# A change to a kernel

A Trainium2 kernel in raw Bass. Each change is traced through the code before it is run; then its result is given, and at the end why.

## The inputs

From the reference program:

~~~python
kernel_name = 'mk_gnn_ffn_d1_gnn_r8_9b7e7c'
~~~

The reference program's inputs, by name, type and shape:

~~~text
x: float32 [1250, 768]
src: int32 [21250]
dst: int32 [21250]
L0_gnn_W1: float32 [1024, 768]
L0_gnn_att_src1: float32 [8, 128]
L0_gnn_att_dst1: float32 [8, 128]
L0_gnn_b1: float32 [1024]
L0_gnn_W2: float32 [768, 1024]
L0_gnn_att_src2: float32 [1, 768]
L0_gnn_att_dst2: float32 [1, 768]
L0_gnn_b2: float32 [768]
L0_ffn_fc1_w: float32 [384, 768]
L0_ffn_fc1_b: float32 [384]
L0_ffn_fc2_w: float32 [768, 384]
L0_ffn_fc2_b: float32 [768]
L0_ffn_gate_pair: float32 [6, 2, 768]
L0_ffn_atom_in_w: float32 [5, 384, 768]
L0_ffn_atom_in_b: float32 [5, 384]
L0_ffn_atom_out_w: float32 [5, 768, 384]
L0_ffn_atom_out_b: float32 [5, 768]
L0_ffn_balance_bias: float32 [6, 2]
~~~

## The kernel

This version passes the check below. Parts that the changes do not touch are left out, as marked.

~~~python
from contextlib import ExitStack
import concourse.bass as bass
from concourse import mybir
F32 = mybir.dt.float32
F32R = mybir.dt.float32r
F16 = mybir.dt.float16
I32 = mybir.dt.int32
ACT = mybir.ActivationFunctionType
ALU = mybir.AluOpType
RMAX = bass.bass_isa.ReduceOp.max
N, D = 1250, 768
H, C = 8, 128
HC = H * C
FH = 384
NE = 21250
NP = 125
NT = N // NP
NG = NT // 2
GW = 2 * NP
CE = 125
NCH = NE // CE
NS = NCH // 2
SUB = 5
NW = NT * SUB
WD = N // NW
TRIP = 3
NTRIP = (NS + TRIP - 1) // TRIP
COLS = 2 * (NS + TRIP * NTRIP)
CLOSE = 16
KD, KC, KF = D // 128, HC // 128, FH // 128
HALF = D // 2
NCLS, NATOM = 6, 5
TOK = 32
QW = D // 4
UNIT0, PIECE = 256, 128
UNITS = [range(0, 8), range(8, NATOM * KF)]
SLOPE = 0.2
EPS = 1e-16
LN_EPS = 1e-5
NORM_EPS = 1e-12
FLOOR = -1e29
FIRST = 8 * NP
TBANK = [0, 1, 6, 7, 0]
TFREE = [0, -3, -2, -1, 1]
ATOM_SRC = [(0, 3), (0, 4), (1, 3), (1, 4), (2, 3), (2, 4)]
def ds(start, size):
    return bass.ds(start, size)
def alone(engine):
    engine.nop(nofuse=True)
def freed(engine, semaphore, value):
    if not (isinstance(value, int) and value <= 0):
        engine.wait_ge(semaphore, value)
def at(hh, k, lag):
    kk = k - lag
    return (kk // NG) % 2, kk % NG, 2 * NG * hh + kk, 2 * hh + kk // NG
def down_bank(i, j):
    return 2 if (i, j) == (NG - 1, 1) else 6
def gnn_ffn_kernel(nc, x, src_cols, dst_cols, dst_rows, W1, W1T, as1T, ad1T, b1c, W2, W2T, as2T, ad2T,
                   b2, fc1T, fc1b, fc2T, fc2b, gate_pair, atom_inT, atom_inb, atom_outT, atom_outb,
                   balance, out):
    h1_d = nc.dram_tensor("h1_scratch", (N, HC), F32).ap()
    row_d = nc.dram_tensor("src_logit_rows", (H, 2, N), F32).ap()
    lc_d = nc.dram_tensor("log_count_scratch", (N, N), F32).ap()
    ctx = ExitStack()
    with ctx:
        def sb(name, shape, dt=F32, where=ctx):
            return where.enter_context(nc.sbuf_tensor(name, shape, dt))
        def sem(name):
            return ctx.enter_context(nc.semaphore(name))
        ident = sb("ident", [128, 128])
# ... lines 71 to 73 left out
        attz = sb("attz", [C, H, 2 * H])
        watt1 = sb("watt1", [128, KD, 2 * H])
# ... lines 76 to 84 left out
        w1n_sb = sb("w1n_sb", [C, H, D], F32, w_ctx)
# ... lines 86 to 90 left out
        atom_w = [sb(f"atom_w{i}", [128, KD * FH], F32, w_ctx) for i in range(2)]
# ... lines 92 to 108 left out
        wrow1 = sb("wrow1", [2 * H, D], F32, early)
# ... lines 110 to 136 left out
        LC = sb("LC", [NP, NT, N])
        p1 = ExitStack()
# ... lines 139 to 147 left out
        var = [sb(f"var{p}", [NP, 1], F32, p1) for p in range(2)]
        rstd = [sb(f"rstd{p}", [NP, 1], F32, p1) for p in range(2)]
        nmr = [sb(f"nmr{p}", [NP, 1], F32, p1) for p in range(2)]
        pad1 = sb("pad1", [128, 150], F32, p1)
        xin = [sb(f"xin{p}", [NP, D], F32, p1) for p in range(2)]
        xn = [sb(f"xn{p}", [NP, D], F32, p1) for p in range(2)]
        w1_hi = sb("w1_hi", [128, KD, HC], F32R, p1)
        whole = ExitStack()
        w1_sb = sb("w1_sb", [128, KD, HC], F32, whole)
        whole.close()
        w1_lo = sb("w1_lo", [128, KD, HC], F32R, p1)
        xT_hi = [sb(f"xT_hi{p}", [128, KD, NP], F32R, p1) for p in range(2)]
        whole = ExitStack()
        xT = [sb(f"xT{p}", [128, KD, NP], F32, whole) for p in range(2)]
        whole.close()
        xT_lo = [sb(f"xT_lo{p}", [128, KD, NP], F32R, p1) for p in range(2)]
        h1st = [sb(f"h1st{p}", [NP, HC], F32, p1) for p in range(2)]
        rows1 = sb("rows1", [H, 2, N], F32, p1)
        tile_rows = [sb(f"tile_rows{p}", [2 * H, NP], F32, p1) for p in range(2)]
        p1.close()
        p3 = ExitStack()
        hT = sb("hT", [C, H, N], F32, p3)
        asb = [sb("asb0", [NP, 2, N], F32, p3), None]
        L = [sb(f"L{r}", [NP, N], F32, p3) for r in range(4)]
        asb[1] = sb("asb1", [NP, 2, N], F32, p3)
        nadh = [sb(f"nadh{q}", [NP, NT], F32, p3) for q in range(2)]
        mx = [sb(f"mx{q}", [NP, NT], F32, p3) for q in range(2)]
        nm = [sb(f"nm{q}", [NP, NT], F32, p3) for q in range(2)]
        den = [sb(f"den{q}", [NP, NT], F32, p3) for q in range(2)]
        dn = [sb(f"dn{q}", [NP, NT], F32, p3) for q in range(2)]
        rden = [sb(f"rden{q}", [NP, NT], F32, p3) for q in range(2)]
        h1s = [sb(f"h1s{q}", [NP, NT, C], F32, p3) for q in range(2)]
        PT = [sb(f"PT{s}", [NP, NT, GW], F32, p3) for s in range(2)]
        tmp = [sb(f"tmp{i}", [C, GW], F32, p3) for i in range(2)]
        rdb = [sb(f"rdb{i}", [C, GW], F32, p3) for i in range(2)]
        wrow2 = sb("wrow2", [2, HC], F32, p3)
        p3.close()
        p4 = ExitStack()
        x2f = [sb(f"x2f{j}", [NP, D], F32, p4) for j in range(2)]
        y5 = [sb(f"y5_{j}", [NP, D], F32, p4) for j in range(2)]
        ost = [sb(f"ost{j}", [NP, D], F32, p4) for j in range(2)]
        yT = sb("yT", [128, KD, 2, NP], F32, p4)
        gT = sb("gT", [128, KF, GW], F32, p4)
        atom_w.append(sb("atom_w2", [128, KD * FH], F32, p4))
        b2_sb = sb("b2_sb", [NP, D], F32, p4)
        pad4 = sb("pad4", [128, 90], F32, p4)
        w2_ctx = ExitStack()
        w2_hi = sb("w2_hi", [128, KC, D + 2], F32R, w2_ctx)
        w2_ctx.close()
# ... lines 197 to 211 left out
        as2c = [sb(f"as2c{p}", [NP, 1], F32, p4) for p in range(2)]
# ... lines 213 to 230 left out
        dots = sb("dots", [NCLS, 2], F32, p4)
        lg = [sb(f"lg{i}", [NCLS, 2], F32, p4) for i in range(4)]
        g1 = [sb(f"g1_{i}", [NCLS, 1], F32, p4) for i in range(6)]
        fc2b_sb = sb("fc2b_sb", [NP, D], F32, p4)
        bo = sb("bo", [NCLS, 2, D], F32, p4)
        p4.close()
        bank = [ctx.enter_context(nc.psum_tensor(f"bank{b}", [128, 512], F32)) for b in range(8)]
        consts_made = sem("consts_made")
        att1_in, att_in, w1n_in, w1_in, w2n_in, w2_in = (sem(n) for n in ("att1_in", "att_in", "w1n_in", "w1_in", "w2n_in", "w2_in"))
        ffn_in, bias_in, edges_in = sem("ffn_in"), sem("bias_in"), sem("edges_in")
        attz_set = sem("attz_set")
        wattp, watt_done = sem("wattp"), sem("watt_done")
        x_in = [sem(f"x_in{p}") for p in range(2)]
        stat_step, rstd_ready, xn_ready, xt_full, xT_ready = (
            sem(n) for n in ("stat_step", "rstd_ready", "xn_ready", "xt_full", "xT_ready"))
        logit_full, logit_rows, column_full, logit_done, h1_full, h1_out = (
            sem(n) for n in ("logit_full", "logit_rows", "column_full", "logit_done", "h1_full", "h1_out"))
        h1_stored = [sem(f"h1_stored{p}") for p in range(2)]
        rows_stored = sem("rows_stored")
# ... lines 250 to 254 left out
        cnt_full, ln_done, lc_done = (sem(n) for n in ("cnt_full", "ln_done", "lc_done"))
        lc_in = [sem(f"lc_in{t}") for t in range(NT)]
        lc_stored = [sem(f"lc_stored{p}") for p in range(2)]
        nmr_ready, asb_first, asb_last, table_in = sem("nmr_ready"), sem("asb_first"), sem("asb_last"), sem("table_in")
        head_in = [sem(f"head_in{q}") for q in range(2)]
        asb_in = [sem(f"asb_in{q}") for q in range(2)]
        nadh_done, stt_done, max_done, nm_ready = (sem(n) for n in ("nadh_done", "stt_done", "max_done", "nm_ready"))
        exp_done, tb_full, tb_evac, agg_done = (sem(n) for n in ("exp_done", "tb_full", "tb_evac", "agg_done"))
# ... lines 263 to 265 left out
        row_full, row_out = sem("row_full"), sem("row_out")
# ... lines 267 to 286 left out
        w1_hi_done, w1_lo_done, xT_lo_done = sem("w1_hi_done"), sem("w1_lo_done"), sem("xT_lo_done")
# ... lines 288 to 290 left out
        def _(sp):
            def load_x(t):
                sp.dma_start(xin[t % 2][:, :], x[t * NP:(t + 1) * NP, :]).then_inc(x_in[t % 2], 16)
            def load_next_x(t):
                sp.wait_ge(xn_ready, t - 1)
                load_x(t)
            def store_lc(t):
                sp.wait_ge(lc_done, t + 1)
                flat = lc_d.rearrange("n m -> (n m)")[t * NP * N:(t + 1) * NP * N]
                sp.dma_start(flat.rearrange("(w p r) -> p w r", w=SUB, p=NP),
                             LCw[t % 2][:, :].rearrange("p (w r) -> p w r", w=SUB)).then_inc(lc_stored[t % 2], 16)
            def load_lc(t):
                sp.wait_ge(lc_stored[t % 2], 16 * (t // 2 + 1))
                sp.dma_start(LC[:, t, :], lc_d[t * NP:(t + 1) * NP, :]).then_inc(lc_in[t], 16)
            def load_w2n(k):
                sp.dma_start(w2n_sb[:, k, :], W2[k * 128:(k + 1) * 128, :]).then_inc(w2n_in, 16)
# ... lines 307 to 316 left out
            sp.dma_start(b1_sb[:, :], b1c).then_inc(bias_in, 16)
            sp.dma_start(fc1b_sb[:, :], fc1b).then_inc(bias_in, 16)
            load_next_x(3)
            sp.wait_ge(wattp, 1)
            load_next_x(4)
            store_lc(0)
            for i in range(1, 8):
                store_lc(i)
                load_lc(i - 1)
                if i + 4 < NT:
                    load_next_x(i + 4)
                if i <= KD:
                    load_w2n(i - 1)
            def load_features(q, h):
                sp.dma_start(h1s[q][:, :, :], h1_d[:, ds(h * C, C)].rearrange("(s p) c -> p s c", p=NP)
                             ).then_inc(head_in[q], 16)
            def load_logits(q, h):
                row = row_d[ds(h, 1), :, :].rearrange("a b n -> a (b n)")
                sp.dma_start(asb[q][:, :, :].rearrange("p b n -> p (b n)"), row.to_broadcast([NP, 2 * N])
                             ).then_inc(asb_in[q], 16)
            store_lc(8)
            load_lc(7)
            sp.wait_ge(rows_stored, 16)
            sp.wait_ge(xt_full, NT)
            sp.dma_start(asb[0][:, :, 0:FIRST], row_d[0:1, :, 0:FIRST].to_broadcast([NP, 2, FIRST])
                         ).then_inc(asb_first, 16)
            store_lc(9)
            load_lc(8)
            for p in range(2):
                sp.wait_ge(h1_stored[p], 16 * NG)
            load_features(0, 0)
            load_lc(9)
            sp.wait_ge(rows_stored, 32)
            load_logits(1, 1)
            load_features(1, 1)
            with sp.Fori(0, H // 2 - 1) as hh:
                for q in range(2):
# ... lines 354 to 419 left out
        def _(pool):
# ... lines 421 to 454 left out
            pool.wait_ge(logit_rows, NT)
            pool.wait_ge(rows_stored, 16)
            pool.dma_start(row_d[:, :, FIRST:N], rows1[:, :, FIRST:N]).then_inc(rows_stored, 16)
            pool.wait_ge(rows_stored, 32)
            pool.wait_ge(xt_full, NT)
            pool.dma_start(asb[0][:, :, FIRST:N], row_d[0:1, :, FIRST:N].to_broadcast([NP, 2, N - FIRST])
                           ).then_inc(asb_last, 16)
            def load_x5(i, j):
                t = 2 * i + j
                pool.dma_start(x5[j][:, :], x[t * NP:(t + 1) * NP, :]).then_inc(x5_in[j], 16)
# ... lines 465 to 489 left out
        @block.scalar
        def _(act):
            act.wait_ge(edges_in, 48)
            act.dma_start(w1n_sb[:, :, :], W1.rearrange("(h c) d -> c h d", c=C)).then_inc(w1n_in, 16)
            act.dma_start(w1_sb[:, :, :], W1T.rearrange("(k p) n -> p k n", p=128)).then_inc(w1_in, 16)
            def normalise(t):
                p = t % 2
                act.wait_ge(nmr_ready, t + 1)
                freed(act, xt_full, t - 1)
                act.activation(xn[p][:, :], xin[p][:, :], ACT.Identity, bias=nmr[p][:, 0:1],
                               scale=rstd[p][:, 0:1]).then_inc(xn_ready, 1)
            def rows_turned(t):
                p = t % 2
                act.wait_ge(xt_full, t + 1)
                freed(act, h1_full, t - 1)
                act.copy(xT[p][:, 0:4, :], bank[3][:, 0:4 * NP].rearrange("p (k n) -> p k n", k=4))
                act.copy(xT[p][:, 4:6, :], bank[4][:, 0:2 * NP].rearrange("p (k n) -> p k n", k=2))
                act.copy(xT_hi[p][:, 0:4, :], bank[3][:, 0:4 * NP].rearrange("p (k n) -> p k n", k=4))
                act.copy(xT_hi[p][:, 4:6, :], bank[4][:, 0:2 * NP].rearrange("p (k n) -> p k n", k=2)
                         ).then_inc(xT_ready, 1)
            def log_counts(t):
                act.wait_ge(cnt_full, t + 1)
                freed(act, lc_stored[t % 2], 16 * (t // 2))
                for b in range(3):
                    c0, c1 = b * 2 * GW, min((b + 1) * 2 * GW, SUB * GW)
                    last = act.activation(LCw[t % 2][:, c0:c1], bank[b][0:NP, 0:c1 - c0], ACT.Ln,
                                          bias=tiny[:, 0:1], scale=2.0)
                last.then_inc(ln_done, 1)
            def features_out(t):
                act.wait_ge(h1_full, t + 1)
                freed(act, h1_stored[t % 2], 16 * (t // 2))
                for half in range(2):
                    c = act.copy(h1st[t % 2][:, half * 512:(half + 1) * 512], bank[6 + half][0:NP, :])
                c.then_inc(h1_out, 1)
            def store_h1(t):
                act.wait_ge(h1_out, t + 1)
                act.dma_start(h1_d[t * NP:(t + 1) * NP, :], h1st[t % 2][:, :]).then_inc(h1_stored[t % 2], 16)
            act.wait_ge(consts_made, 4)
            act.activation(nmr[0][:, :], tiny[:, :], ACT.Ln, bias=tiny[:, 0:1], scale=2.0).then_inc(table_in, 1)
            normalise(0)
            rows_turned(0)
            normalise(1)
            rows_turned(1)
            log_counts(0)
            act.wait_ge(w1_in, 16)
            for k in range(KD):
                act.copy(w1_hi[:, k, :], w1_sb[:, k, :]).then_inc(w1_hi_done, 1)
            normalise(2)
            log_counts(1)
            for i in range(1, NT):
                features_out(i - 1)
                if i + 1 < NT:
                    log_counts(i + 1)
                store_h1(i - 1)
# ... lines 544 to 585 left out
            def relu(hh, k, first=False, last=False):
# ... lines 587 to 589 left out
                q, g, n, h = at(hh, k, lag)
                if first and k == lag:
                    act.wait_ge(bias_in, 16 * 2)
                    for p in range(2):
                        act.wait_ge(lc_stored[p], 16 * NG)
                act.wait_ge(mul_done, n + 1)
                act.activation(hT[:, ds(h, 1), g * GW:(g + 1) * GW].rearrange("c h n -> c (h n)"),
                               tmp[(k - lag) % 2][:, :], ACT.Relu, bias=b1_sb[:, ds(h, 1)], scale=1.0
                               ).then_inc(relu_done, 1)
            def step(hh, k, **at_end):
                evac(hh, k, **at_end)
                rdb_copy(hh, k, **at_end)
                if not (at_end.get("first") and k == 0):
                    exp(hh, k, **at_end)
                relu(hh, k, **at_end)
# ... lines 605 to 624 left out
            def tile_of_hT(p, i):
                freed(act, h2_full, 2 * i + (p - 1))
                act.copy(h1Tt_hi[p][:, :, :], hT[:, :, ds((2 * i + p) * NP, NP)]).then_inc(tile_ready, 1)
            def h2_out(p, i):
                act.wait_ge(h2_full, 2 * i + (p + 1))
                act.copy(h2[:, ds(2 * i + p, 1), 0:HALF].rearrange("p t n -> p (t n)"),
                         bank[2 * p][0:NP, 0:HALF]).then_inc(h2a_done, 1)
# ... lines 632 to 700 left out
        def _(pe):
            def spans_turned():
                pe.wait_ge(consts_made, 2)
                pe.wait_ge(span_step, 5)
                pe.transpose(bank[7][0:2 * NW, 0:NS], vv[:, :], ident[0:NS, 0:NS]).then_inc(span_turned, 1)
                pe.wait_ge(span_step, 6)
                pe.transpose(bank[7][0:1, 128:128 + 2 * NW], vm[:, :], ident[0:2 * NW, 0:2 * NW]
                             ).then_inc(span_turned, 1)
            def count_edges(t):
                trips = pe.value_load(plan[0:1, NT + t:NT + t + 1], min_val=1, max_val=32 * NT * NTRIP + 31)
                count = (trips & 31).with_bounds(min_val=1, max_val=NTRIP)
                before = (trips >> 5).with_bounds(min_val=0, max_val=NT * NTRIP)
                freed(pe, ln_done, t)
                if t == NT - 1:
                    pe.wait_ge(ln_done, NT - 1)
                for b, width in enumerate((2 * GW, 2 * GW, GW)):
                    pe.matmul(bank[b][0:NP, 0:width], zeros16[:, 0:NP],
                              iota2[:, :, :].rearrange("p r j -> p (r j)")[:, 0:width],
                              start=True, stop=False, skip_group_check=True)
                with pe.Fori(0, count) as c:
                    for w in range(SUB):
                        pe.wait_ge(hot_ready[w], before + c + 1)
                        for q in range(TRIP):
                            for j in range(2):
                                mm = pe.matmul(bank[w // 2][0:NP, (w % 2) * GW:(w % 2 + 1) * GW], hotk[w][:, q, :, j],
                                               hotr[w][:, q, :, j], start=False, stop=False, skip_group_check=True)
                        mm.then_inc(hot_used[w], 1)
                for b in range(3):
                    mm = pe.matmul(bank[b][0:NP, 0:CLOSE], zeros16[:, 0:NP],
                                   iota2[:, :, :].rearrange("p r j -> p (r j)")[:, 0:CLOSE],
                                   start=False, stop=True, skip_group_check=True)
                mm.then_inc(cnt_full, 1)
            def turn(t):
                pe.wait_ge(xn_ready, t + 1)
                freed(pe, xT_ready, t)
                for k in range(KD):
                    b, c = (3, k) if k < 4 else (4, k - 4)
                    mm = pe.transpose(bank[b][:, c * NP:(c + 1) * NP], xn[t % 2][:, k * 128:(k + 1) * 128],
                                      ident[0:NP, 0:NP])
                mm.then_inc(xt_full, 1)
            def logit_products(t):
                pe.wait_ge(xT_ready, t + 1)
                freed(pe, logit_done, t)
                for k in range(KD):
                    mm = pe.matmul(bank[5][0:2 * H, 0:NP], watt1[:, k, :], xT[t % 2][:, k, :],
                                   start=(k == 0), stop=(k == KD - 1))
                mm.then_inc(logit_full, 1)
            def logit_columns(t):
                pe.wait_ge(logit_rows, t + 1)
                alone(pe)
                pe.transpose(bank[5][0:NP, 128:128 + 2 * H], tile_rows[t % 2][:, :], ident[0:2 * H, 0:2 * H]
                             ).then_inc(column_full, 1)
            def products(t):
                freed(pe, h1_out, t)
                for part, (rows, weights) in enumerate(((xT_hi, w1_hi), (xT_hi, w1_lo), (xT_lo, w1_hi))):
                    if part == 2:
                        pe.wait_ge(xT_lo_done, t + 1)
                    for half in range(2):
                        for k in range(KD):
                            if t == 0 and half == 0 and part < 2:
                                pe.wait_ge((w1_hi_done, w1_lo_done)[part], k + 1)
                            mm = pe.matmul(bank[6 + half][0:NP, :], rows[t % 2][:, k, :],
                                           weights[:, k, half * 512:(half + 1) * 512],
                                           start=(part == 0 and k == 0), stop=(part == 2 and k == KD - 1))
                    if part == 1:
                        logit_columns(t)
                mm.then_inc(h1_full, 1)
            spans_turned()
            turn(0)
            pe.wait_ge(consts_made, 14)
            pe.wait_ge(plan_ready, 1)
            count_edges(0)
            turn(1)
            pe.wait_ge(w1n_in, 16)
            pe.wait_ge(attz_set, 3)
            for h in range(H):
                for c in range(4):
                    mm = pe.matmul(bank[6][32 * c:32 * c + 2 * H, 0:QW], attz[:, h, :], w1n_sb[:, h, c * QW:(c + 1) * QW],
                                   start=(h == 0), stop=(h == H - 1))
            mm.then_inc(wattp, 1)
            count_edges(1)
            pe.wait_ge(watt_done, 1)
            for k in range(KD):
                mm = pe.transpose(bank[5][:, 2 * H * k:2 * H * (k + 1)], wrow1[:, k * 128:(k + 1) * 128],
                                  ident[0:2 * H, 0:2 * H])
            mm.then_inc(wattp, 1)
            pe.wait_ge(watt_done, 2)
            for i in range(NT):
                logit_products(i)
                if 1 <= i < NT - 1:
                    turn(i + 1)
                products(i)
                if i + 2 < NT:
# ... lines 794 to 802 left out
            def turn_bank(hh, k, b, first=False, last=False):
                lag = 1
                if (first and k < lag) or (last and k - lag >= 2 * NG):
                    return
                q, g, n, h = at(hh, k, lag)
                if b == 0:
                    pe.wait_ge(exp_done, n + 1)
                if not (first and k == lag and b < 4):
                    pe.wait_ge(tb_evac, NG * n + TFREE[b])
                for s in range(2):
                    for j in range(2):
                        mm = pe.transpose(bank[TBANK[b]][0:NP, (2 * s + j) * NP:(2 * s + j + 1) * NP],
                                          L[(2 * (k - lag) + j) % 4][:, (2 * b + s) * NP:(2 * b + s + 1) * NP],
                                          ident[0:NP, 0:NP])
                mm.then_inc(tb_full, 1)
            def aggregate(hh, k, b, first=False, last=False):
                lag = 2
                if (first and k < lag) or (last and k - lag >= 2 * NG):
                    return
                q, g, n, h = at(hh, k, lag)
                if b == 0:
                    pe.wait_ge(tb_evac, NG * n + NG)
                    if g == 0:
                        pe.wait_ge(head_in[q], 16 * (hh + 1))
                    if not (first and k - lag < 2):
                        pe.wait_ge(mul_done, n + -1)
                for s in range(2 * b, 2 * b + 2):
                    mm = pe.matmul(bank[2 + (k - lag) % 2][:, 0:GW], h1s[q][:, s, :], PT[(k - lag) % 2][:, s, :],
                                   start=(s == 0), stop=(s == NT - 1))
                if b == 4:
                    mm.then_inc(agg_done, 1)
            def spread(hh, k, first=False, last=False):
# ... lines 835 to 840 left out
                    pe.wait_ge(rdb_ready, n + -1)
                for j in range(2):
                    t = 2 * g + j
                    mm = pe.matmul(bank[4 + (k - lag) % 2][:, j * NP:(j + 1) * NP],
                                   rden[q][:, t:t + 1].to_broadcast([NP, C]), ident[0:NP, 0:NP],
                                   start=True, stop=True)
                mm.then_inc(rdb_full, 1)
            def step(hh, k, **at_end):
                for b in range(4):
                    turn_bank(hh, k, b, **at_end)
                spread(hh, k, **at_end)
                aggregate(hh, k, 0, **at_end)
                turn_bank(hh, k, 4, **at_end)
                for b in range(1, 5):
                    aggregate(hh, k, b, **at_end)
            pe.wait_ge(h1_out, NT)
            pe.wait_ge(ln_done, NT)
            for k in range(2 * NG):
                if k == 2:
# ... lines 860 to 875 left out
            def second_features(p, i):
                pe.wait_ge(tile_ready, 2 * i + (p + 1))
                freed(pe, h2a_done, 2 * i + (p - 1))
                freed(pe, h2b_done, 2 * i + (p - 1))
                for part, (rows, weights, split) in enumerate(((h1Tt_hi, w2_hi, w2_hi_done), (h1Tt_hi, w2_lo, w2_lo_done),
                                                               (h1Tt_lo, w2_hi, None))):
                    if part == 2:
                        pe.wait_ge(tile_lo_done, 2 * i + (p + 1))
                    for k in range(KC):
                        if part < 2 and p == 0 and isinstance(i, int) and i == 0:
                            pe.wait_ge(split, k + 1)
                        for b, (c0, w) in enumerate(((0, HALF), (HALF, HALF + 2))):
                            mm = pe.matmul(bank[2 * p + b][0:NP, 0:w], rows[p][:, k, :], weights[:, k, c0:c0 + w],
                                           start=(part == 0 and k == 0), stop=(part == 2 and k == KC - 1))
                mm.then_inc(h2_full, 1)
            def spread_logits(p, i):
                pe.wait_ge(h2b_done, 2 * i + (p + 1))
                freed(pe, row_out, 2 * i + (p - 1))
                pe.matmul(bank[4 + p][0:NP, 0:NP], as2c[p][:, 0:1].to_broadcast([NP, NP]), ident[0:NP, 0:NP],
                          start=True, stop=True).then_inc(row_full, 1)
            second_features(0, 0)
            second_features(1, 0)
            spread_logits(0, 0)
# ... lines 899 to 1040 left out
        def _(dve):
            def statistics(t):
                p = t % 2
                dve.wait_ge(x_in[p], 16 * (t // 2 + 1))
                for b in range(2):
                    s = dve.bn_stats(stats[p][:, b, :], xin[p][:, b * HALF:(b + 1) * HALF])
                s.then_inc(stat_step, 1)
                dve.wait_ge(stat_step, 3 * t + 1)
                freed(dve, nmr_ready, t - 1)
                alone(dve)
                dve.bn_aggr(mv[p][:, :], stats[p][:, :, :]).then_inc(stat_step, 1)
                dve.wait_ge(stat_step, 3 * t + 2)
                dve.tensor_scalar(var[p][:, :], mv[p][:, 1:2], LN_EPS, None, ALU.add).then_inc(stat_step, 1)
# ... lines 1054 to 1092 left out
            def then(ins):
                planned[0] += 1
                ins.then_inc(plan_step, 1)
                dve.wait_ge(plan_step, planned[0])
# ... lines 1097 to 1116 left out
            dve.tensor_copy(plan[:, :], packed[:, :]).then_inc(plan_ready, 1)
            def local_rows(t):
                dve.tensor_scalar(g16[t % 2][:, :], gcol[:, :], -float(t * SUB * NP), None, ALU.add).then_inc(g16_set, 1)
            def one_hots(t):
                starts = dve.value_load(plan[0:1, t:t + 1], min_val=0, max_val=(NS << 15) - 1)
                trips = dve.value_load(plan[0:1, NT + t:NT + t + 1], min_val=1, max_val=32 * NT * NTRIP + 31)
                start = (starts >> 15).with_bounds(min_val=0, max_val=NS - 1)
                count = (trips & 31).with_bounds(min_val=1, max_val=NTRIP)
                before = (trips >> 5).with_bounds(min_val=0, max_val=NT * NTRIP)
                dve.wait_ge(g16_set, t + 1)
                with dve.Fori(0, count) as c:
                    for w in range(SUB):
                        away = ((starts >> (3 * w)) & 7).with_bounds(min_val=0, max_val=7)
                        pair = (start + away + TRIP * c).with_bounds(min_val=0, max_val=COLS // 2 - TRIP)
                        dve.wait_ge(hot_used[w], before + c + 1)
                        dve.tensor_tensor(hotr[w][:, :, :, :],
                                          iota2[:, 0:GW, :].unsqueeze(1).to_broadcast([CE, TRIP, GW, 2]),
                                          r16[:, ds(2 * pair, 2 * TRIP)].rearrange("p (q j) -> p q j", j=2)
                                          .unsqueeze(2).to_broadcast([CE, TRIP, GW, 2]), ALU.is_equal)
                        dve.tensor_tensor(hotk[w][:, :, :, :],
                                          iota2[:, w * NP:(w + 1) * NP, :].unsqueeze(1).to_broadcast([CE, TRIP, NP, 2]),
                                          g16[t % 2][:, ds(2 * pair, 2 * TRIP)].rearrange("p (q j) -> p q j", j=2)
                                          .unsqueeze(2).to_broadcast([CE, TRIP, NP, 2]), ALU.is_equal
                                          ).then_inc(hot_ready[w], 1)
                if t + 1 < NT:
                    local_rows(t + 1)
            def mend(t):
                dve.wait_ge(ln_done, t + 1)
                v = LCw[t % 2][:, :]
                dve.scalar_tensor_tensor(v, v, 1e30, v, ALU.mult, ALU.min).then_inc(lc_done, 1)
            def logits_out(t):
                p = t % 2
                dve.wait_ge(logit_full, t + 1)
                freed(dve, column_full, t - 1)
                dve.tensor_copy(tile_rows[p][:, :], bank[5][0:2 * H, 0:NP])
                dve.tensor_copy(rows1[:, 0, t * NP:(t + 1) * NP], bank[5][0:H, 0:NP])
                dve.tensor_scalar(rows1[:, 1, t * NP:(t + 1) * NP], bank[5][0:H, 0:NP], SLOPE, None, ALU.mult
                                  ).then_inc(logit_rows, 1)
                dve.tensor_tensor(xT_lo[p][:, :, :], xT[p][:, :, :], xT_hi[p][:, :, :].bitcast(F32), ALU.subtract
                                  ).then_inc(xT_lo_done, 1)
            def logit_columns_out(t):
                dve.wait_ge(column_full, t + 1)
                dve.tensor_scalar(nad1[:, :, t], bank[5][0:NP, 128 + H:128 + 2 * H], SLOPE - 1.0, None, ALU.mult
                                  ).then_inc(logit_done, 1)
            def wrow2_out():
                dve.wait_ge(wattp, 3)
                for p in range(2):
                    dve.wait_ge(h1_stored[p], 16 * NG)
                dve.wait_ge(rows_stored, 32)
                for c in range(4):
                    r = dve.tensor_copy(wrow2[:, c * 256:(c + 1) * 256], bank[4][32 * c:32 * c + 2, 0:256])
                r.then_inc(watt_done, 1)
            def watt2_out():
                dve.wait_ge(wattp, 4)
# ... lines 1171 to 1182 left out
            local_rows(0)
            dve.wait_ge(plan_ready, 1)
            dve.wait_ge(consts_made, 14)
            one_hots(0)
            statistics(2)
            one_hots(1)
            for k in range(KD):
                dve.wait_ge(w1_hi_done, k + 1)
                dve.tensor_tensor(w1_lo[:, k, :], w1_sb[:, k, :], w1_hi[:, k, :].bitcast(F32), ALU.subtract
                                  ).then_inc(w1_lo_done, 1)
                if k == 1:
                    dve.wait_ge(wattp, 1)
                    for c in range(4):
                        r = dve.tensor_copy(wrow1[:, c * QW:(c + 1) * QW], bank[6][32 * c:32 * c + 2 * H, 0:QW])
                    r.then_inc(watt_done, 1)
                if k == 4:
                    dve.wait_ge(wattp, 2)
                    dve.tensor_copy(watt1[:, :, :], bank[5][:, 0:2 * H * KD].rearrange("p (k c) -> p k c", k=KD)
                                    ).then_inc(watt_done, 1)
            mend(0)
            for i in range(NT):
                logits_out(i)
                if i + 3 < NT:
                    statistics(i + 3)
                if i + 2 < NT:
                    one_hots(i + 2)
                logit_columns_out(i)
                if i + 1 < NT:
                    mend(i + 1)
            dve.wait_ge(logit_done, NT)
            dve.wait_ge(h1_full, NT)
            def logits(hh, k, first=False, last=False):
                if last:
                    return
# ... lines 1217 to 1226 left out
                for j in range(2):
                    r, t = (2 * k + j) % 4, 2 * g + j
                    if not (first and k < 2):
                        dve.wait_ge(tb_full, NG * n + -NG)
                    dve.scalar_tensor_tensor(L[r][:, :], asb[q][:, 1, :], nadh[q][:, t:t + 1], asb[q][:, 0, :],
                                             ALU.add, ALU.max).then_inc(stt_done, 1)
                for j in range(2):
                    r, t = (2 * k + j) % 4, 2 * g + j
# ... lines 1235 to 1265 left out
            def step(hh, k, **at_end):
                logits(hh, k, **at_end)
                reciprocals(hh, k, **at_end)
                multiply(hh, k, **at_end)
# ... lines 1270 to 1303 left out
            def tile_row(p, i):
                row_of(bank[4 + p], 2 * i + p, (2 * i + p) * NP, NP)
# ... lines 1306 to 1469 left out
def kernel(**inputs):
# ... lines 1471 to 1503 left out
    for name, value in fed.items():
        value = np.ascontiguousarray(value)
        arrays[f"in_{name}"] = value
        args.append(nc.dram_tensor(f"in_{name}", value.shape, mybir.dt.from_np(value.dtype), kind="ExternalInput").ap())
    out = nc.dram_tensor("out_0", (N, D), F32, kind="ExternalOutput").ap()
# ... lines 1509 to 1512 left out
~~~

## The check

Each version is built for the chip and then run in the instruction-level simulator with its race detector on. The run must end, and the outputs must be finite and agree with the reference within bounds. A version can fail by a data race, a semaphore race, a deadlock, NaN or inf, wrong values, a read of memory that it has not written, or a refusal by the build. The simulator fills memory that was never written with NaN and refuses most reads of bytes that still belong to an earlier tile.

## Change 1, to the kernel above

~~~diff
--- before.py
+++ after.py
@@ -148,7 +148,6 @@
         var = [sb(f"var{p}", [NP, 1], F32, p1) for p in range(2)]
         rstd = [sb(f"rstd{p}", [NP, 1], F32, p1) for p in range(2)]
         nmr = [sb(f"nmr{p}", [NP, 1], F32, p1) for p in range(2)]
-        pad1 = sb("pad1", [128, 150], F32, p1)
         xin = [sb(f"xin{p}", [NP, D], F32, p1) for p in range(2)]
         xn = [sb(f"xn{p}", [NP, D], F32, p1) for p in range(2)]
         w1_hi = sb("w1_hi", [128, KD, HC], F32R, p1)
@@ -166,31 +165,23 @@
         tile_rows = [sb(f"tile_rows{p}", [2 * H, NP], F32, p1) for p in range(2)]
         p1.close()
         p3 = ExitStack()
-        hT = sb("hT", [C, H, N], F32, p3)
         asb = [sb("asb0", [NP, 2, N], F32, p3), None]
         L = [sb(f"L{r}", [NP, N], F32, p3) for r in range(4)]
         asb[1] = sb("asb1", [NP, 2, N], F32, p3)
+        h1s = [sb(f"h1s{q}", [NP, NT, C], F32, p3) for q in range(2)]
         nadh = [sb(f"nadh{q}", [NP, NT], F32, p3) for q in range(2)]
         mx = [sb(f"mx{q}", [NP, NT], F32, p3) for q in range(2)]
         nm = [sb(f"nm{q}", [NP, NT], F32, p3) for q in range(2)]
         den = [sb(f"den{q}", [NP, NT], F32, p3) for q in range(2)]
         dn = [sb(f"dn{q}", [NP, NT], F32, p3) for q in range(2)]
         rden = [sb(f"rden{q}", [NP, NT], F32, p3) for q in range(2)]
-        h1s = [sb(f"h1s{q}", [NP, NT, C], F32, p3) for q in range(2)]
-        PT = [sb(f"PT{s}", [NP, NT, GW], F32, p3) for s in range(2)]
         tmp = [sb(f"tmp{i}", [C, GW], F32, p3) for i in range(2)]
         rdb = [sb(f"rdb{i}", [C, GW], F32, p3) for i in range(2)]
         wrow2 = sb("wrow2", [2, HC], F32, p3)
+        PT = [sb(f"PT{s}", [NP, NT, GW], F32, p3) for s in range(2)]
+        hT = sb("hT", [C, H, N], F32, p3)
         p3.close()
         p4 = ExitStack()
-        x2f = [sb(f"x2f{j}", [NP, D], F32, p4) for j in range(2)]
-        y5 = [sb(f"y5_{j}", [NP, D], F32, p4) for j in range(2)]
-        ost = [sb(f"ost{j}", [NP, D], F32, p4) for j in range(2)]
-        yT = sb("yT", [128, KD, 2, NP], F32, p4)
-        gT = sb("gT", [128, KF, GW], F32, p4)
-        atom_w.append(sb("atom_w2", [128, KD * FH], F32, p4))
-        b2_sb = sb("b2_sb", [NP, D], F32, p4)
-        pad4 = sb("pad4", [128, 90], F32, p4)
         w2_ctx = ExitStack()
         w2_hi = sb("w2_hi", [128, KC, D + 2], F32R, w2_ctx)
         w2_ctx.close()
@@ -231,6 +222,14 @@
         dots = sb("dots", [NCLS, 2], F32, p4)
         lg = [sb(f"lg{i}", [NCLS, 2], F32, p4) for i in range(4)]
         g1 = [sb(f"g1_{i}", [NCLS, 1], F32, p4) for i in range(6)]
+        pad4 = sb("pad4", [128, 104], F32, p4)
+        x2f = [sb(f"x2f{j}", [NP, D], F32, p4) for j in range(2)]
+        y5 = [sb(f"y5_{j}", [NP, D], F32, p4) for j in range(2)]
+        ost = [sb(f"ost{j}", [NP, D], F32, p4) for j in range(2)]
+        yT = sb("yT", [128, KD, 2, NP], F32, p4)
+        gT = sb("gT", [128, KF, GW], F32, p4)
+        atom_w.append(sb("atom_w2", [128, KD * FH], F32, p4))
+        b2_sb = sb("b2_sb", [NP, D], F32, p4)
         fc2b_sb = sb("fc2b_sb", [NP, D], F32, p4)
         bo = sb("bo", [NCLS, 2, D], F32, p4)
         p4.close()
@@ -256,6 +255,7 @@
         lc_in = [sem(f"lc_in{t}") for t in range(NT)]
         lc_stored = [sem(f"lc_stored{p}") for p in range(2)]
         nmr_ready, asb_first, asb_last, table_in = sem("nmr_ready"), sem("asb_first"), sem("asb_last"), sem("table_in")
+        head_first = sem("head_first")
         head_in = [sem(f"head_in{q}") for q in range(2)]
         asb_in = [sem(f"asb_in{q}") for q in range(2)]
         nadh_done, stt_done, max_done, nm_ready = (sem(n) for n in ("nadh_done", "stt_done", "max_done", "nm_ready"))
@@ -317,14 +317,12 @@
             sp.dma_start(b1_sb[:, :], b1c).then_inc(bias_in, 16)
             sp.dma_start(fc1b_sb[:, :], fc1b).then_inc(bias_in, 16)
             load_next_x(3)
-            sp.wait_ge(wattp, 1)
-            load_next_x(4)
             store_lc(0)
             for i in range(1, 8):
                 store_lc(i)
                 load_lc(i - 1)
-                if i + 4 < NT:
-                    load_next_x(i + 4)
+                if i == 1:
+                    sp.wait_ge(wattp, 1)
                 if i <= KD:
                     load_w2n(i - 1)
             def load_features(q, h):
@@ -334,19 +332,26 @@
                 row = row_d[ds(h, 1), :, :].rearrange("a b n -> a (b n)")
                 sp.dma_start(asb[q][:, :, :].rearrange("p b n -> p (b n)"), row.to_broadcast([NP, 2 * N])
                              ).then_inc(asb_in[q], 16)
+            sp.wait_ge(rows_stored, 16)
+            sp.wait_ge(cnt_full, NT)
+            sp.dma_start(asb[0][:, :, 0:FIRST], row_d[0:1, :, 0:FIRST].to_broadcast([NP, 2, FIRST])
+                         ).then_inc(asb_first, 16)
             store_lc(8)
             load_lc(7)
-            sp.wait_ge(rows_stored, 16)
-            sp.wait_ge(xt_full, NT)
-            sp.dma_start(asb[0][:, :, 0:FIRST], row_d[0:1, :, 0:FIRST].to_broadcast([NP, 2, FIRST])
-                         ).then_inc(asb_first, 16)
+            for p in range(2):
+                sp.wait_ge(h1_stored[p], 16 * (NG - 1))
+            sp.wait_ge(xn_ready, NT)
+            sp.dma_start(h1s[0][:, 0:8, :], h1_d[0:FIRST, 0:C].rearrange("(s p) c -> p s c", p=NP)
+                         ).then_inc(head_first, 16)
             store_lc(9)
             load_lc(8)
             for p in range(2):
                 sp.wait_ge(h1_stored[p], 16 * NG)
-            load_features(0, 0)
+            sp.dma_start(h1s[0][:, 8:NT, :], h1_d[FIRST:N, 0:C].rearrange("(s p) c -> p s c", p=NP)
+                         ).then_inc(head_in[0], 16)
             load_lc(9)
             sp.wait_ge(rows_stored, 32)
+            sp.wait_ge(xt_full, NT)
             load_logits(1, 1)
             load_features(1, 1)
             with sp.Fori(0, H // 2 - 1) as hh:
@@ -456,7 +461,7 @@
             pool.wait_ge(rows_stored, 16)
             pool.dma_start(row_d[:, :, FIRST:N], rows1[:, :, FIRST:N]).then_inc(rows_stored, 16)
             pool.wait_ge(rows_stored, 32)
-            pool.wait_ge(xt_full, NT)
+            pool.wait_ge(cnt_full, NT)
             pool.dma_start(asb[0][:, :, FIRST:N], row_d[0:1, :, FIRST:N].to_broadcast([NP, 2, N - FIRST])
                            ).then_inc(asb_last, 16)
             def load_x5(i, j):
@@ -490,8 +495,9 @@
         @block.scalar
         def _(act):
             act.wait_ge(edges_in, 48)
+            for k in range(0, KD, 3):
+                act.dma_start(w1_sb[:, k:k + 3, :], W1T.rearrange("(k p) n -> p k n", p=128)[:, k:k + 3, :]).then_inc(w1_in, 16)
             act.dma_start(w1n_sb[:, :, :], W1.rearrange("(h c) d -> c h d", c=C)).then_inc(w1n_in, 16)
-            act.dma_start(w1_sb[:, :, :], W1T.rearrange("(k p) n -> p k n", p=128)).then_inc(w1_in, 16)
             def normalise(t):
                 p = t % 2
                 act.wait_ge(nmr_ready, t + 1)
@@ -526,18 +532,27 @@
                 act.dma_start(h1_d[t * NP:(t + 1) * NP, :], h1st[t % 2][:, :]).then_inc(h1_stored[t % 2], 16)
             act.wait_ge(consts_made, 4)
             act.activation(nmr[0][:, :], tiny[:, :], ACT.Ln, bias=tiny[:, 0:1], scale=2.0).then_inc(table_in, 1)
+            def load_x(t):
+                act.wait_ge(xn_ready, t - 1)
+                act.dma_start(xin[t % 2][:, :], x[t * NP:(t + 1) * NP, :]).then_inc(x_in[t % 2], 16)
             normalise(0)
             rows_turned(0)
             normalise(1)
+            for k in range(KD):
+                if k % 3 == 0:
+                    act.wait_ge(w1_in, 16 * (k // 3 + 1))
+                act.copy(w1_hi[:, k, :], w1_sb[:, k, :]).then_inc(w1_hi_done, 1)
             rows_turned(1)
             log_counts(0)
-            act.wait_ge(w1_in, 16)
-            for k in range(KD):
-                act.copy(w1_hi[:, k, :], w1_sb[:, k, :]).then_inc(w1_hi_done, 1)
             normalise(2)
+            features_out(0)
+            load_x(4)
             log_counts(1)
             for i in range(1, NT):
-                features_out(i - 1)
+                if i > 1:
+                    features_out(i - 1)
+                    if i + 3 < NT:
+                        load_x(i + 3)
                 if i + 1 < NT:
                     log_counts(i + 1)
                 store_h1(i - 1)
@@ -590,8 +605,6 @@
                 q, g, n, h = at(hh, k, lag)
                 if first and k == lag:
                     act.wait_ge(bias_in, 16 * 2)
-                    for p in range(2):
-                        act.wait_ge(lc_stored[p], 16 * NG)
                 act.wait_ge(mul_done, n + 1)
                 act.activation(hT[:, ds(h, 1), g * GW:(g + 1) * GW].rearrange("c h n -> c (h n)"),
                                tmp[(k - lag) % 2][:, :], ACT.Relu, bias=b1_sb[:, ds(h, 1)], scale=1.0
@@ -762,7 +775,7 @@
                             mm = pe.matmul(bank[6 + half][0:NP, :], rows[t % 2][:, k, :],
                                            weights[:, k, half * 512:(half + 1) * 512],
                                            start=(part == 0 and k == 0), stop=(part == 2 and k == KD - 1))
-                    if part == 1:
+                    if t > 0 and part == (0 if t == NT - 1 else 1):
                         logit_columns(t)
                 mm.then_inc(h1_full, 1)
             spans_turned()
@@ -771,23 +784,28 @@
             pe.wait_ge(plan_ready, 1)
             count_edges(0)
             turn(1)
+            pe.wait_ge(xT_ready, 1)
+            products(0)
             pe.wait_ge(w1n_in, 16)
             pe.wait_ge(attz_set, 3)
             for h in range(H):
                 for c in range(4):
-                    mm = pe.matmul(bank[6][32 * c:32 * c + 2 * H, 0:QW], attz[:, h, :], w1n_sb[:, h, c * QW:(c + 1) * QW],
+                    mm = pe.matmul(bank[5][32 * c:32 * c + 2 * H, 0:QW], attz[:, h, :], w1n_sb[:, h, c * QW:(c + 1) * QW],
                                    start=(h == 0), stop=(h == H - 1))
             mm.then_inc(wattp, 1)
             count_edges(1)
             pe.wait_ge(watt_done, 1)
             for k in range(KD):
-                mm = pe.transpose(bank[5][:, 2 * H * k:2 * H * (k + 1)], wrow1[:, k * 128:(k + 1) * 128],
+                mm = pe.transpose(bank[5][:, 256 + 2 * H * k:256 + 2 * H * (k + 1)], wrow1[:, k * 128:(k + 1) * 128],
                                   ident[0:2 * H, 0:2 * H])
             mm.then_inc(wattp, 1)
             pe.wait_ge(watt_done, 2)
-            for i in range(NT):
+            logit_products(0)
+            count_edges(2)
+            logit_columns(0)
+            for i in range(1, NT):
                 logit_products(i)
-                if 1 <= i < NT - 1:
+                if i < NT - 1:
                     turn(i + 1)
                 products(i)
                 if i + 2 < NT:
@@ -807,6 +825,8 @@
                 q, g, n, h = at(hh, k, lag)
                 if b == 0:
                     pe.wait_ge(exp_done, n + 1)
+                if first and k == lag and b == 2:
+                    pe.wait_ge(h1_out, NT)
                 if not (first and k == lag and b < 4):
                     pe.wait_ge(tb_evac, NG * n + TFREE[b])
                 for s in range(2):
@@ -823,6 +843,8 @@
                 if b == 0:
                     pe.wait_ge(tb_evac, NG * n + NG)
                     if g == 0:
+                        if first and k == lag:
+                            pe.wait_ge(head_first, 16)
                         pe.wait_ge(head_in[q], 16 * (hh + 1))
                     if not (first and k - lag < 2):
                         pe.wait_ge(mul_done, n + -1)
@@ -841,9 +863,8 @@
                     pe.wait_ge(rdb_ready, n + -1)
                 for j in range(2):
                     t = 2 * g + j
-                    mm = pe.matmul(bank[4 + (k - lag) % 2][:, j * NP:(j + 1) * NP],
-                                   rden[q][:, t:t + 1].to_broadcast([NP, C]), ident[0:NP, 0:NP],
-                                   start=True, stop=True)
+                    mm = pe.transpose(bank[4 + (k - lag) % 2][:, j * NP:(j + 1) * NP],
+                                      rden[q][:, t:t + 1].to_broadcast([NP, C]), ident[0:NP, 0:NP])
                 mm.then_inc(rdb_full, 1)
             def step(hh, k, **at_end):
                 for b in range(4):
@@ -853,7 +874,6 @@
                 turn_bank(hh, k, 4, **at_end)
                 for b in range(1, 5):
                     aggregate(hh, k, b, **at_end)
-            pe.wait_ge(h1_out, NT)
             pe.wait_ge(ln_done, NT)
             for k in range(2 * NG):
                 if k == 2:
@@ -891,8 +911,8 @@
             def spread_logits(p, i):
                 pe.wait_ge(h2b_done, 2 * i + (p + 1))
                 freed(pe, row_out, 2 * i + (p - 1))
-                pe.matmul(bank[4 + p][0:NP, 0:NP], as2c[p][:, 0:1].to_broadcast([NP, NP]), ident[0:NP, 0:NP],
-                          start=True, stop=True).then_inc(row_full, 1)
+                pe.transpose(bank[4 + p][0:NP, 0:NP], as2c[p][:, 0:1].to_broadcast([NP, NP]), ident[0:NP, 0:NP]
+                             ).then_inc(row_full, 1)
             second_features(0, 0)
             second_features(1, 0)
             spread_logits(0, 0)
@@ -1117,9 +1137,11 @@
             dve.tensor_copy(plan[:, :], packed[:, :]).then_inc(plan_ready, 1)
             def local_rows(t):
                 dve.tensor_scalar(g16[t % 2][:, :], gcol[:, :], -float(t * SUB * NP), None, ALU.add).then_inc(g16_set, 1)
-            def one_hots(t):
+            def plan_of(t):
                 starts = dve.value_load(plan[0:1, t:t + 1], min_val=0, max_val=(NS << 15) - 1)
                 trips = dve.value_load(plan[0:1, NT + t:NT + t + 1], min_val=1, max_val=32 * NT * NTRIP + 31)
+                return starts, trips
+            def one_hots(t, starts, trips):
                 start = (starts >> 15).with_bounds(min_val=0, max_val=NS - 1)
                 count = (trips & 31).with_bounds(min_val=1, max_val=NTRIP)
                 before = (trips >> 5).with_bounds(min_val=0, max_val=NT * NTRIP)
@@ -1140,6 +1162,7 @@
                                           ).then_inc(hot_ready[w], 1)
                 if t + 1 < NT:
                     local_rows(t + 1)
+                    return plan_of(t + 1)
             def mend(t):
                 dve.wait_ge(ln_done, t + 1)
                 v = LCw[t % 2][:, :]
@@ -1152,6 +1175,9 @@
                 dve.tensor_copy(rows1[:, 0, t * NP:(t + 1) * NP], bank[5][0:H, 0:NP])
                 dve.tensor_scalar(rows1[:, 1, t * NP:(t + 1) * NP], bank[5][0:H, 0:NP], SLOPE, None, ALU.mult
                                   ).then_inc(logit_rows, 1)
+            def rows_lower(t):
+                p = t % 2
+                dve.wait_ge(xT_ready, t + 1)
                 dve.tensor_tensor(xT_lo[p][:, :, :], xT[p][:, :, :], xT_hi[p][:, :, :].bitcast(F32), ALU.subtract
                                   ).then_inc(xT_lo_done, 1)
             def logit_columns_out(t):
@@ -1160,9 +1186,6 @@
                                   ).then_inc(logit_done, 1)
             def wrow2_out():
                 dve.wait_ge(wattp, 3)
-                for p in range(2):
-                    dve.wait_ge(h1_stored[p], 16 * NG)
-                dve.wait_ge(rows_stored, 32)
                 for c in range(4):
                     r = dve.tensor_copy(wrow2[:, c * 256:(c + 1) * 256], bank[4][32 * c:32 * c + 2, 0:256])
                 r.then_inc(watt_done, 1)
@@ -1183,34 +1206,36 @@
             local_rows(0)
             dve.wait_ge(plan_ready, 1)
             dve.wait_ge(consts_made, 14)
-            one_hots(0)
-            statistics(2)
-            one_hots(1)
+            ahead = one_hots(0, *plan_of(0))
             for k in range(KD):
                 dve.wait_ge(w1_hi_done, k + 1)
                 dve.tensor_tensor(w1_lo[:, k, :], w1_sb[:, k, :], w1_hi[:, k, :].bitcast(F32), ALU.subtract
                                   ).then_inc(w1_lo_done, 1)
-                if k == 1:
-                    dve.wait_ge(wattp, 1)
-                    for c in range(4):
-                        r = dve.tensor_copy(wrow1[:, c * QW:(c + 1) * QW], bank[6][32 * c:32 * c + 2 * H, 0:QW])
-                    r.then_inc(watt_done, 1)
-                if k == 4:
-                    dve.wait_ge(wattp, 2)
-                    dve.tensor_copy(watt1[:, :, :], bank[5][:, 0:2 * H * KD].rearrange("p (k c) -> p k c", k=KD)
-                                    ).then_inc(watt_done, 1)
+            rows_lower(0)
+            ahead = one_hots(1, *ahead)
+            statistics(2)
+            dve.wait_ge(wattp, 1)
+            for c in range(4):
+                r = dve.tensor_copy(wrow1[:, c * QW:(c + 1) * QW], bank[5][32 * c:32 * c + 2 * H, 0:QW])
+            r.then_inc(watt_done, 1)
             mend(0)
+            dve.wait_ge(wattp, 2)
+            dve.tensor_copy(watt1[:, :, :], bank[5][:, 256:256 + 2 * H * KD].rearrange("p (k c) -> p k c", k=KD)
+                            ).then_inc(watt_done, 1)
             for i in range(NT):
                 logits_out(i)
+                if i > 0:
+                    rows_lower(i)
+                if i + 2 < NT:
+                    ahead = one_hots(i + 2, *ahead)
+                logit_columns_out(i)
                 if i + 3 < NT:
                     statistics(i + 3)
-                if i + 2 < NT:
-                    one_hots(i + 2)
-                logit_columns_out(i)
                 if i + 1 < NT:
                     mend(i + 1)
             dve.wait_ge(logit_done, NT)
-            dve.wait_ge(h1_full, NT)
+            dve.wait_ge(cnt_full, NT)
+            dve.wait_ge(xt_full, NT)
             def logits(hh, k, first=False, last=False):
                 if last:
                     return
@@ -1228,6 +1253,8 @@
                     r, t = (2 * k + j) % 4, 2 * g + j
                     if not (first and k < 2):
                         dve.wait_ge(tb_full, NG * n + -NG)
+                    elif k == 1:
+                        dve.wait_ge(lc_stored[0], 16 * NG)
                     dve.scalar_tensor_tensor(L[r][:, :], asb[q][:, 1, :], nadh[q][:, t:t + 1], asb[q][:, 0, :],
                                              ALU.add, ALU.max).then_inc(stt_done, 1)
                 for j in range(2):
~~~

### Trace

1. The diff in order.
 - SBUF: `pad1` goes; `hT`, `h1s`, `PT` and the p4 tiles move; `pad4` grows to 104.
 - Semaphore `head_first` is added.
 - SP: x loads 4..9 leave; the `asb[0]`, `h1s[0]` and `load_logits(1, 1)` loads get other waits. Pool: `xt_full` becomes `cnt_full`.
 - ACT: `w1_sb` is loaded by two DMAs on `w1_in`; the `w1_hi` copies move up; `load_x` and `features_out(0)` are placed; relu loses its `lc_stored` waits.
 - PE: `products(0)` goes early; the attention product moves from bank 6 to bank 5; columns 256 on serve the transposes; `logit_columns(0)` and `count_edges(2)` move; the `h1_out` wait moves and a `head_first` wait is added; two spreads become transposes.
 - DVE: `plan_of`; `rows_lower` is split out of `logits_out`; `wrow2_out` loses waits; `statistics` and the watt copies move; `lc_stored[0]` is awaited at k == 1.

2. Layout. `pad1` frees 600 bytes per partition, and the p3 tiles are only reordered. The p4 tiles overlay them, with `pad4` growing by 56 bytes. Part of the p4 list is left out, so the total cannot be formed; growth is small. What each moved p3 tile overlays depends on left-out tiles too.

3. x loads. `load_x(4)` on ACT waits `xn_ready` 3, so `normalise(2)` has read `xin[0]`, and `statistics(2)` came before that through `nmr_ready`. x(2) raised `x_in[0]` to 32 earlier, so x(4) makes 48 with no other load of that parity in flight. At i = 2, `load_x(5)` waits `xn_ready` 4; at i = 6, `load_x(9)` waits 8. The loop's own `normalise` calls are in left-out lines. The printed counts agree.

4. The w1 load. Before: one DMA, `act.wait_ge(w1_in, 16)`. After: `for k in range(0, KD, 3)` issues k = 0 and k = 3, each `.then_inc(w1_in, 16)`, back to back with no wait between. The reader: k = 0 waits `16 * (0 // 3 + 1)` = 16; k = 3 waits 32. Can the increments of the second DMA meet the wait for 16? The DMA page of the Trainium skill says that a DMA's 16 is made up of increments from engines that finish independently, that completion is not FIFO per issuing engine, and that with two DMAs in flight on one semaphore the lower wait can pass before the first has landed. Nothing between issue and wait separates them: `w1n_in` is another semaphore, and `normalise(0)`, `rows_turned(0)` and `normalise(1)` wait on neither. Eight engines of each DMA finishing would give 16 with `w1_sb[:, 0:3, :]` only partly there. The k = 3 wait for 32 is sound; the k = 0 wait is not. This is a wait that different increments can meet.

5. Is such an intermediate wait normal here? Contrast: `lc_in` has one semaphore per tile; `h1_stored` has one per parity, with `features_out` waiting before reuse; Pool waits `rows_stored` 16 before its store that raises it to 32. `edges_in` is awaited at 48. None of these closes `w1_in`, and the finding of step 4 remains.

6. PE start. `products(0)` writes banks 6 and 7. Bank 7 held the span transposes, whose use ends before `plan_ready`, which PE awaited. The attention product now fills bank 5, partitions 32c to 32c+15, columns 0:192. DVE copies it and raises `watt_done` to 1; PE then transposes into columns 256:352; DVE copies `watt1`, `watt_done` 2; only then does `logit_products(0)` start bank 5 again. The bank is handed over in order.

7. `rows_lower(0)`. It waits `xT_ready` 1 and writes `xT_lo[0]` from `xT[0]`. Does it destroy something still needed? `xT` is allocated in `whole`, closed, and `xT_lo` then has the same shapes from the same point: `xT_lo[0]` sits on `xT[0]`. The reader `logit_products(0)` uses `xT[t % 2][:, k, :]`, after `watt_done` 2, which DVE signals after `rows_lower(0)`. So tile 0's logits are formed from the residual x - hi instead of x. Before, the subtraction followed `logit_full` 1. For i >= 1 `logits_out(i)` still waits `logit_full` i + 1 ahead of `rows_lower(i)`, so only tile 0 suffers. The accesses are ordered, but the bytes of `xT[0]` that 125 nodes' logits need are overwritten.

8. Progress. DVE: `one_hots(0)`, six `w1_lo`, `rows_lower(0)`, `one_hots(1)`, `statistics(2)`. PE: `count_edges(0)`, `turn(1)`, `products(0)`, attention, `count_edges(1)`. ACT: w1 copies, `rows_turned(1)`, `log_counts(0)` giving `ln_done` 1 for `count_edges(1)`, `normalise(2)`, `features_out(0)`, `log_counts(1)` giving 2 for `count_edges(2)`. DVE's `one_hots(2)` follows `logits_out(0)`, and `logit_columns_out(0)` is served after `count_edges(2)`. Middle trip i = 5: logit rows and `rows_lower(5)` precede `one_hots(7)`, so `products(5)` can finish and `count_edges(7)` runs. At t = 9 the columns come after part 0, with `logit_rows` 10 already due. No cycle is visible.

9. Tail. PE waits `head_first` 16 and `head_in[0]` 16, each for one DMA of `h1s[0]`; `h1_stored[p]` >= 64 covers tiles 0..7, since store 8 is issued only after 64 was seen. `rden` broadcast through `pe.transpose` is an fp32 transpose into fp32 PSUM of [NP, C], the same values as with the identity. Removed waits in relu and `wrow2_out` depend on overlays partly left out. `lc_stored[0]` at k == 1 is the replacement on DVE; which `LCw` bytes meet `L[3]` is not shown.

10. Weighing. Two faults stand: the shared `w1_in`, met at the start of ACT's work and a matter for the race detector, and the overwritten `xT[0]`, certain on every schedule. The detector should speak before any comparison takes place. The forecast is a semaphore race on `w1_in`, with the overwritten `xT[0]` as the alternative should the detector take the two DMAs of one queue as ordered.

Verdict before the run: it fails with a semaphore race (chance of passing: 4 in 100).

### Result

The version failed with a semaphore race.

~~~text
SemaphoreRace: Activation (I-452) waits for semaphore $104 w1_in >= 16, which can be met by Activation (I-437) (incremented it to 16) and also by Activation (I-438) (incremented it to 32): on hardware the wait may pass after either.
~~~

## Trying a fix

Step 4 found it: Activation's wait on `w1_in >= 16` can be met by I-437 or I-438, the two unseparated loads. Each half needs its own semaphore. Step 7's overwritten `xT[0]` needs mending too: tile 0's logits can sum `xT_hi[0]` and `xT_lo[0]`, keeping `products(0)` early.

~~~diff
--- before.py
+++ after.py
@@ -257,4 +257,5 @@
         nmr_ready, asb_first, asb_last, table_in = sem("nmr_ready"), sem("asb_first"), sem("asb_last"), sem("table_in")
         head_first = sem("head_first")
+        w1_late = sem("w1_late")
         head_in = [sem(f"head_in{q}") for q in range(2)]
         asb_in = [sem(f"asb_in{q}") for q in range(2)]
@@ -497,5 +498,6 @@
             act.wait_ge(edges_in, 48)
             for k in range(0, KD, 3):
-                act.dma_start(w1_sb[:, k:k + 3, :], W1T.rearrange("(k p) n -> p k n", p=128)[:, k:k + 3, :]).then_inc(w1_in, 16)
+                act.dma_start(w1_sb[:, k:k + 3, :], W1T.rearrange("(k p) n -> p k n", p=128)[:, k:k + 3, :]
+                              ).then_inc(w1_in if k == 0 else w1_late, 16)
             act.dma_start(w1n_sb[:, :, :], W1.rearrange("(h c) d -> c h d", c=C)).then_inc(w1n_in, 16)
             def normalise(t):
@@ -541,5 +543,5 @@
             for k in range(KD):
                 if k % 3 == 0:
-                    act.wait_ge(w1_in, 16 * (k // 3 + 1))
+                    act.wait_ge(w1_in if k == 0 else w1_late, 16)
                 act.copy(w1_hi[:, k, :], w1_sb[:, k, :]).then_inc(w1_hi_done, 1)
             rows_turned(1)
@@ -755,7 +757,11 @@
                 pe.wait_ge(xT_ready, t + 1)
                 freed(pe, logit_done, t)
-                for k in range(KD):
-                    mm = pe.matmul(bank[5][0:2 * H, 0:NP], watt1[:, k, :], xT[t % 2][:, k, :],
-                                   start=(k == 0), stop=(k == KD - 1))
+                if t == 0:
+                    moving = [r[0][:, k, :].bitcast(F32) for r in (xT_hi, xT_lo) for k in range(KD)]
+                else:
+                    moving = [xT[t % 2][:, k, :] for k in range(KD)]
+                for m, rows in enumerate(moving):
+                    mm = pe.matmul(bank[5][0:2 * H, 0:NP], watt1[:, m % KD, :], rows,
+                                   start=(m == 0), stop=(m == len(moving) - 1))
                 mm.then_inc(logit_full, 1)
             def logit_columns(t):
~~~

Each wait for 16 now has a single DMA that can meet it. The twelve matmuls of tile 0 rebuild x as high plus low part; both parts are complete before `watt_done` 2 and are overwritten only after `turn(2)`, which PE issues later. One semaphore is added. The remaining risk is a data race over the moved tiles, whose overlays rest on left-out lines, or a fault in the removed waits; passing seems likelier than not. Chance of passing: 77 in 100.

The patched version passed the check.

The run confirms that the patched version passes; it was not run on a chip. The patch cures the `w1_in` race: each load has its own semaphore, both stay in flight, and the early first copies remain. Nothing of the change is given up, but tile 0's logits now take twelve matmuls instead of six. Step 7's fault rests on the printed code alone. Separate semaphores are not the only cure: one wait for 32 ahead of the first copy would also be sound, but it would hold the first three copies until both loads have landed.

## Why change 1 failed

A wait must have one set of increments that can meet it. The DMA page of the Trainium skill gives the ground: a DMA's 16 comes from engines that finish independently, so the lower wait can pass early and a chip could copy stale bytes of `w1_sb[:, 0:3, :]` into `w1_hi`. Before the change, one DMA and one wait for 16 protected these lines; the wait for 32 was the total and sound.

The trace in hindsight. The forecast was right, and by the real cause. Step 4 decided it, and it holds. The result settles the choice left open in step 10: the checker does not take the two DMAs of one queue as ordered. Step 7's second fault was not run to its effect. The code supports it, and the patched version avoids it by letting tile 0's logits read `xT_hi[0]` and `xT_lo[0]` in place of the overwritten `xT[0]`. Steps 2, 3, 6, 8 and 9 leaned partly on left-out lines: the layout, later `normalise` calls, the use of bank 7, the loop's tail and the `LCw` overlay.

To carry over. When one load is split into several DMAs issued together, check each wait that asks for less than the total: every increment that it does not count must be ordered after that wait or after the increments that it counts. When a write into an overlaid buffer is moved earlier, check that all readers of the old bytes still come before it.
